# A change to a kernel

A Trainium2 kernel in Tile. Each change is traced through the code before it is run; then its result is given, and at the end why.

## The inputs

The reference program's inputs, by name, type and shape:

~~~text
L0_attn_x: float32 [8, 512, 256]
L0_attn_Wq: float32 [256, 256]
L0_attn_Wk: float32 [256, 256]
L0_attn_Wv: float32 [256, 256]
L0_attn_Wo: float32 [256, 256]
L0_attn_Wck: float32 [256, 16]
L0_attn_Wcv: float32 [256, 16]
L0_attn_Wg: float32 [16, 3]
L0_attn_bg: float32 [3]
L0_ffn_Wg: float32 [256, 1024]
L0_ffn_bg: float32 [1024]
L0_ffn_Wu: float32 [256, 1024]
L0_ffn_bu: float32 [1024]
L0_ffn_Wd: float32 [1024, 256]
L0_ffn_bd: float32 [256]
L0_ffn_Wq: float32 [256, 512]
L0_ffn_keys: float32 [4, 64, 2, 64]
L0_ffn_down_embed: float32 [1024, 256]
L0_ffn_up_embed: float32 [1024, 256]
~~~

## The kernel

This version passes the check below.

~~~python
import numpy as np
import ml_dtypes
import concourse.bass as bass
import concourse.tile as tile
from concourse import mybir
from concourse._compat import with_exitstack
F32 = mybir.dt.float32
BF16 = mybir.dt.bfloat16
U32 = mybir.dt.uint32
AF = mybir.ActivationFunctionType
ALU = mybir.AluOpType
AX = mybir.AxisListType
PSUM = bass.MemoryType.PSUM
P = 128
B, T, DM = 8, 512, 256
H, D = 16, 16
G = 16
NB = T // G
WIN = 32
NT = T // P
R = 4
TH = 2 * P
DCD = 1024
NEXP = 1024
NK = 64
PH = 4
KPH = 8
NX = NEXP // NK
EPS = 1e-5
D1 = D + 1
PVLAG = 2
OUT = -1.0e30
BIG = 3.0e38
HALF_BIG = 1.0e38
_CONST_COLS = [
    ("ident", P), ("any", 1), ("grp", 4), ("head4", H), ("rank", NK * KPH), ("x64", NX),
]
_BF_COLS = [
    ("identb", P), ("win", P + WIN), ("caus", P), ("causT", P), ("bandT", P), ("prevT", WIN),
    ("cmask", NT * NB), ("eA", P), ("eB", T),
]
def _offsets(cols):
    off, n = {}, 0
    for name, w in cols:
        off[name] = (n, n + w)
        n += w
    return off, n
_OFF, NCONST = _offsets(_CONST_COLS)
_BOFF, NBF = _offsets(_BF_COLS)
def shape_constants():
    p = np.arange(P)[:, None]
    q = np.arange(P)[None]
    c = np.zeros((P, NCONST), np.float32)
    m = np.zeros((P, NBF), np.float32)
    def put(name, v):
        a, b = _OFF[name]
        c[:, a:b] = v
    def putb(name, v):
        a, b = _BOFF[name]
        m[:, a:b] = v
    put("ident", np.eye(P))
    put("any", p >= G)
    put("grp", p // 32 == np.arange(4)[None])
    put("head4", p // NB == np.arange(H)[None] % 4)
    put("rank", (NK * np.arange(NK)[:, None] + np.arange(KPH)[None]).reshape(1, -1))
    put("x64", NK * np.arange(NX)[None])
    putb("identb", np.eye(P))
    back = p + WIN - np.arange(P + WIN)[None]
    putb("win", np.where((back >= 0) & (back <= WIN), 0.0, OUT))
    putb("caus", np.where(q <= p, 0.0, OUT))
    putb("causT", np.where(p <= q, 0.0, OUT))
    putb("bandT", np.where((q - p >= 0) & (q - p <= WIN), 0.0, OUT))
    putb("prevT", np.where(np.arange(WIN)[None] <= p % WIN, 0.0, OUT))
    pos = P * np.arange(NT)[None, :, None] + p[:, :, None]
    n = np.arange(NB)[None, None]
    low = -(1.0 + n / 128.0) * 2.0 ** 100
    putb("cmask", np.where(pos >= (n + 1) * G, 0.0, low).reshape(P, -1))
    r = np.arange(G)[:, None]
    a, b = _BOFF["eA"]
    m[:G, a:b] = (q % 32) - G == r
    a, b = _BOFF["eB"]
    m[:G, a:b] = (np.arange(T)[None] // G) % G == r
    return c, m.astype(ml_dtypes.bfloat16)
def bc(ap, axis, n):
    a = ap.unsqueeze(axis)
    shape = list(a.shape)
    shape[axis] = n
    return a.to_broadcast(shape)
def in_turns(*gens):
    live = [[g, n, 0] for g, n in gens if g is not None]
    while live:
        it = min(live, key=lambda e: (e[2] + 1) / e[1])
        it[2] += 1
        if next(it[0], StopIteration) is StopIteration:
            live.remove(it)
@with_exitstack
def tile_kernel(ctx, tc, x, wq32, wk32, wqT, wv, wo, wck, wcv, wga, bga, wg, bg, wu, bu, wd, bd,
                wpq, keysT, deT, ue, consts, constb, out):
    nc = tc.nc
    mm, vec, act, pool = nc.tensor.matmul, nc.vector, nc.scalar, nc.gpsimd
    cp = ctx.enter_context(tc.tile_pool(name="const", bufs=1))
    w1 = ctx.enter_context(tc.tile_pool(name="w1", bufs=1))
    w2 = ctx.enter_context(tc.tile_pool(name="w2", bufs=2))
    w3 = ctx.enter_context(tc.tile_pool(name="w3", bufs=3))
    w4 = ctx.enter_context(tc.tile_pool(name="w4", bufs=4))
    ps_s = ctx.enter_context(tc.tile_pool(name="ps_s", bufs=3, space=PSUM))
    ps_e = ctx.enter_context(tc.tile_pool(name="ps_e", bufs=2, space=PSUM))
    ps_a = ctx.enter_context(tc.tile_pool(name="ps_a", bufs=1, space=PSUM))
    ps_m = ctx.enter_context(tc.tile_pool(name="ps_m", bufs=2, space=PSUM))
    def pm(shape):
        return ps_m.tile(shape, F32, name="pm", tag="pm")
    def load_x(b):
        t = w2.tile([P, NT, DM], F32, name="xb", tag="xb")
        nc.sync.dma_start(out=t, in_=x[b].rearrange("(i p) d -> p i d", p=P))
        return t
    def weight(name, src, shape, dt=F32):
        t = cp.tile(shape, dt, name=name, tag=name)
        nc.sync.dma_start(out=t, in_=src)
        return t
    def chunks(ap):
        return ap.rearrange("(c p) n -> p c n", p=P)
    xb0 = load_x(0)
    cst = weight("cst", consts, [P, NCONST])
    cbf = weight("cbf", constb, [P, NBF], BF16)
    def const(name):
        a, b = _OFF[name]
        return cst[:, a:b]
    def bconst(name, rows=slice(0, P)):
        a, b = _BOFF[name]
        return cbf[rows, a:b]
    ident, identb = const("ident"), bconst("identb")
    cmask = bconst("cmask").rearrange("p (i n) -> p i n", n=NB)
    rankc = const("rank").rearrange("p (y j) -> p y j", j=KPH)
    wk_s = weight("wk_s", chunks(wk32), [P, 2, 512])
    wq_s = weight("wq_s", chunks(wq32), [P, 2, 512])
    wv_s = weight("wv_s", chunks(wv), [P, 2, DM])
    wga_s = weight("wga_s", wga, [P, 3])
    bga_s = weight("bga_s", bga.partition_broadcast(P), [P, 3])
    wqT_s = w1.tile([P, 2, DM], F32, name="wqT_s", tag="m")
    nc.sync.dma_start(out=wqT_s, in_=chunks(wqT))
    bdk = cp.tile([P, G, P], F32, name="bdk", tag="bdk")
    bdv = cp.tile([P, G, P], F32, name="bdv", tag="bdv")
    vec.memset(bdk, 0.0)
    pool.memset(bdv, 0.0)
    for j in range(4):
        nc.sync.dma_start(out=bdk[32 * j:32 * j + D, :, 32 * j:32 * j + D],
                          in_=wck.rearrange("(g d) e -> d g e", d=D))
    for h in range(8):
        nc.sync.dma_start(out=bdv[h * D:(h + 1) * D, :, h * D:(h + 1) * D],
                          in_=wcv.rearrange("(g d) e -> d g e", d=D))
    keys_s = cp.tile([P, 4, P], F32, name="keys_s", tag="keys_s")
    pool.memset(keys_s, 0.0)
    for p in range(2):
        for h in range(PH):
            r = (h % 2) * 64
            nc.sync.dma_start(out=keys_s[r:r + 64, 2 * p + h // 2, r:r + 64], in_=keysT[p, h])
    wpq_s = weight("wpq_s", chunks(wpq), [P, 2, 512])
    deT_s = weight("deT_s", chunks(deT), [P, 2, NEXP])
    wg_s = weight("wg_s", chunks(wg), [P, 2, DCD])
    wu_s = weight("wu_s", chunks(wu), [P, 2, DCD])
    bg_s = weight("bg_s", bg, [P, 8])
    bu_s = weight("bu_s", bu, [P, 8])
    wo_s = weight("wo_s", chunks(wo), [P, 2, DM])
    wd_s = weight("wd_s", chunks(wd), [P, 8, DM])
    ue_s = weight("ue_s", chunks(ue), [P, 8, DM])
    bd_s = weight("bd_s", bd.partition_broadcast(P), [P, DM])
    eps_s = cp.tile([P, 1], F32, name="eps_s", tag="eps_s")
    vec.memset(eps_s, EPS)
    v17 = cp.tile([P, NT, H, D1], F32, name="v17", tag="v17")
    pool.memset(v17[:, :, :, D:], 1.0)
    vl17 = cp.tile([P, NT - 1, H, D1], F32, name="vl17", tag="vl17")
    pool.memset(vl17, 0.0)
    vc17 = cp.tile([P, H, D1], F32, name="vc17", tag="vc17")
    pool.tensor_copy(vc17[:, :, D], const("head4"))
    lg = cp.tile([P, H, 4 + NB], F32, name="lg", tag="lg")
    vec.memset(lg[:, :, :4], BIG)
    ext = cp.tile([P, 3, 4, 4, 32], F32, name="ext", tag="ext")
    pool.memset(ext, 0.0)
    pw = pm([P, 2, 3])
    for c in range(2):
        for n in range(2):
            mm(pw[:, c, :], wqT_s[:, n, c * P:(c + 1) * P], wga_s, start=n == 0, stop=n == 1)
    wgq = cp.tile([P, 2, 3], F32, name="wgq", tag="wgq")
    act.activation(wgq, pw, AF.Copy, scale=1.0 / H)
    class Row:
        pass
    def layernorm(s):
        xb = s.xb
        mv = w2.tile([P, NT, 2], F32, name="mv", tag="mv")
        for i in range(NT):
            st = w2.tile([P, 6], F32, name="st", tag="st")
            vec.bn_stats(out=st, in_=xb[:, i, :])
            vec.bn_aggr(out=mv[:, i, :], in_=st)
        ve = w2.tile([P, NT], F32, name="ve", tag="ve")
        vec.tensor_scalar(ve, mv[:, :, 1], EPS, None, ALU.add)
        rs = w2.tile([P, NT], F32, name="rs", tag="rs")
        act.activation(rs, mv[:, :, 1], AF.Sqrt, bias=eps_s)
        vec.reciprocal(rs, rs)
        cor = w2.tile([P, NT], F32, name="cor", tag="cor")
        vec.tensor_tensor(cor, rs, rs, ALU.mult)
        vec.tensor_tensor(cor, cor, ve, ALU.mult)
        vec.tensor_scalar(cor, cor, -0.5, 1.5, ALU.mult, ALU.add)
        vec.tensor_tensor(rs, rs, cor, ALU.mult)
        yield
        s.xnT = w2.tile([P, 2, T], F32, name="xnT", tag="xnT")
        for i in range(NT):
            xn = w1.tile([P, DM], F32, name="xn", tag="xn")
            vec.tensor_scalar(xn, xb[:, i, :], mv[:, i, 0:1], rs[:, i:i + 1],
                              ALU.subtract, ALU.mult)
            pt = pm([P, 2, P])
            for c in range(2):
                nc.tensor.transpose(pt[:, c, :], xn[:, c * P:(c + 1) * P], ident)
            act.copy(s.xnT[:, :, i * P:(i + 1) * P], pt)
            yield
        pool.tensor_tensor(xb, xb, bc(bd_s, 1, NT), ALU.add)
        yield
    def prepare_keys(s):
        s.k32 = w2.tile([P, 4, T], F32, name="k32", tag="k32")
        for g in range(4):
            pt = pm([P, T])
            for kc in range(2):
                mm(pt, wk_s[:, kc, g * P:(g + 1) * P], s.xnT[:, kc, :], start=kc == 0, stop=False)
            mm(pt, bconst("eA", slice(0, G)), bconst("eB", slice(0, G)), start=False, stop=True)
            act.copy(s.k32[:, g, :], pt)
            yield
        pk = pm([P, 4, NB])
        kv = s.k32.rearrange("p q (n g) -> p q n g", g=G)
        for g in range(G):
            mm(pk, bdk[:, g, :], kv[:, :, :, g], start=g == 0, stop=g == G - 1)
        s.kcbd = w1.tile([P, 4, 4, NB], F32, name="kcbd", tag="kcbd")
        vec.tensor_tensor(s.kcbd, bc(pk, 2, 4), bc(bc(const("grp"), 1, 4), 3, NB), ALU.mult)
        pg = pm([P, NT, 3])
        for i in range(NT):
            for c in range(2):
                mm(pg[:, i, :], s.xnT[:, c, i * P:(i + 1) * P], wgq[:, c, :],
                   start=c == 0, stop=c == 1)
        gt = w2.tile([P, 3, NT], F32, name="gt", tag="gt")
        for n, br in enumerate((1, 2, 0)):
            vec.tensor_tensor(gt[:, n, :], pg[:, :, br], bga_s[:, br:br + 1].to_broadcast([P, NT]),
                              ALU.add)
        gm = w2.tile([P, NT], F32, name="gm", tag="gm")
        vec.tensor_tensor(gm, gt[:, 0, :], gt[:, 1, :], ALU.max)
        vec.tensor_tensor(gm, gm, gt[:, 2, :], ALU.max)
        vec.tensor_tensor(gt, gt, bc(gm, 1, 3), ALU.subtract)
        act.activation(gt, gt, AF.Exp)
        vec.tensor_tensor(gm, gt[:, 0, :], gt[:, 1, :], ALU.add)
        vec.tensor_tensor(gm, gm, gt[:, 2, :], ALU.add)
        vec.reciprocal(gm, gm)
        vec.tensor_tensor(gt, gt, bc(gm, 1, 3), ALU.mult)
        vec.tensor_tensor(gt[:, 2, 0:1], gt[:, 2, 0:1], const("any"), ALU.mult)
        s.gt = gt
        yield
    def prepare_values(s):
        vT = w1.tile([P, 2, T], F32, name="vT", tag="m")
        for c in range(2):
            pt = pm([P, T])
            for kc in range(2):
                mm(pt, wv_s[:, kc, c * P:(c + 1) * P], s.xnT[:, kc, :], start=kc == 0, stop=kc == 1)
            act.copy(vT[:, c, :], pt)
            yield
        pv = pm([P, 2, NB])
        vv = vT.rearrange("p c (n g) -> p c n g", g=G)
        for g in range(G):
            mm(pv, bdv[:, g, :], vv[:, :, :, g], start=g == 0, stop=g == G - 1)
        vcs = w1.tile([P, 2, 4, NB], F32, name="vcs", tag="sums")
        act.copy(vcs, bc(pv, 2, 4))
        pvt = pm([P, 2, P])
        for c in range(2):
            nc.tensor.transpose(pvt[:, c, :], vcs[:, c].rearrange("p j n -> p (j n)"), ident)
        vec.tensor_tensor(vc17[:, :, :D], pvt.rearrange("p c (h d) -> p (c h) d", d=D),
                          bc(const("head4"), 2, D), ALU.mult)
        yield
        for i2 in range(2):
            pt = pm([P, 2, DM])
            for i in range(2):
                at = (2 * i2 + i) * P
                for kc in range(2):
                    mm(pt[:, i, :], s.xnT[:, kc, at:at + P], wv_s[:, kc, :],
                       start=kc == 0, stop=kc == 1)
            act.copy(v17[:, 2 * i2:2 * i2 + 2, :, :D],
                     pt.rearrange("p i (h d) -> p i h d", d=D))
            for k in range(2 * i2, min(2 * i2 + 2, NT - 1)):
                for j in range(4):
                    nc.sync.dma_start(
                        out=vl17[32 * j:32 * j + 32, k].rearrange(
                            "p (g j) d -> p g j d", j=4)[:, :, j, :],
                        in_=v17[P - WIN:, k].rearrange("p (g j) d -> p g j d", j=4)[:, :, j, :])
            yield
    class Tile:
        def __init__(self, row, i):
            self.row, self.i = row, i
    def logits(t):
        s, i = t.row, t.i
        at = slice(i * P, (i + 1) * P)
        t.q32 = w2.tile([P, 4, P], F32, name="q32", tag="q32")
        pt = pm([P, 4, P])
        for g in range(4):
            for kc in range(2):
                mm(pt[:, g, :], wq_s[:, kc, g * P:(g + 1) * P], s.xnT[:, kc, at],
                   start=kc == 0, stop=kc == 1)
        act.activation(t.q32, pt, AF.Copy, scale=1.0 / 4.0)
        nk = i + 1
        nb = nk * (P // G)
        pc = pm([P, H, NB])
        for g in range(4):
            mm(pc[:, 4 * g:4 * g + 4, :].rearrange("p h n -> p (h n)"), t.q32[:, g, :],
               s.kcbd[:, g].rearrange("p h n -> p (h n)"), start=g == 0, stop=False,
               skip_group_check=True)
        mm(pc, identb, bc(cmask[:, i, :], 1, H), start=False, stop=True, skip_group_check=True)
        act.copy(lg[:, :, 4:], pc)
        yield
        t.bm = w2.tile([P, 4, 4, NB], F32, name="bm", tag="bm")
        t.ml = w2.tile([P, 4, 4], F32, name="ml", tag="ml")
        ng = 4 if i == 0 else 2 if i == 1 else 1
        wd_ = P if i == 0 else P + WIN
        lo = nk * P - wd_
        wmask = bc(bconst("win")[:, P + WIN - wd_:], 1, ng)
        late = []
        for g0 in range(0, 4, ng):
            for j in range(4):
                rows = slice(32 * j, 32 * j + D)
                sp = ps_s.tile([P, ng, nk * P], F32, name="s", tag="s")
                for g in range(ng):
                    mm(sp[:, g, :], t.q32[rows, g0 + g, :], s.k32[rows, g0 + g, :nk * P],
                       start=g == 0, stop=i > 0 and g == ng - 1, skip_group_check=True)
                if i == 0:
                    mm(sp, identb, bc(bconst("caus"), 1, ng), start=False, stop=True,
                       skip_group_check=True)
                vec.tensor_reduce(t.bm[:, g0:g0 + ng, j, :nb],
                                  sp.rearrange("p g (n e) -> p g n e", e=G), AX.X, ALU.max)
                mm(sp[:, :, lo:], identb, wmask, start=False, stop=True, skip_group_check=True)
                late.append((t.ml[:, g0:g0 + ng, j], sp[:, :, lo:]))
                if len(late) > 1:
                    vec.tensor_reduce(*late.pop(0), AX.X, ALU.max)
                yield
        vec.tensor_reduce(*late.pop(0), AX.X, ALU.max)
        yield
    def select(t):
        s, i = t.row, t.i
        nb = (i + 1) * (P // G)
        t8 = w2.tile([P, H, 8], F32, name="t8", tag="t8")
        for h in range(H):
            vec.max(out=t8[:, h, :], in_=lg[:, h, 4:4 + nb])
            if h % 4 == 3:
                yield
        mx = w2.tile([P, H], F32, name="mx", tag="mx")
        pool.tensor_copy(mx, t8[:, :, 0])
        t.ec = w1.tile([P, H, NB], F32, name="ec", tag="ec")
        vec.memset(t8[:, :, R:], BIG)
        mr = w1.tile([P, H, 4 + NB], F32, name="mr", tag="mr")
        for h in range(H):
            vec.match_replace(out=mr[:, h, :4 + nb], in_to_replace=t8[:, h, :],
                              in_values=lg[:, h, :4 + nb], imm_value=BIG)
            if h % 4 == 3:
                yield
        pool.tensor_tensor(t.ec, lg[:, :, 4:], bc(mx, 2, NB), ALU.subtract)
        sel = mr[:, :, 4:]
        vec.tensor_scalar(sel[:, :, :nb], sel[:, :, :nb], HALF_BIG, OUT, ALU.is_lt, ALU.mult)
        bmf = t.bm.rearrange("p g j n -> p (g j) n")
        vec.tensor_tensor(bmf[:, :, :nb], bmf[:, :, :nb], sel[:, :, :nb], ALU.add)
        ms = w2.tile([P, H], F32, name="ms", tag="ms")
        vec.tensor_reduce(ms, bmf[:, :, :nb], AX.X, ALU.max)
        yield
        for kk in range((nb + G - 1) // G):
            w = min(G, nb - G * kk)
            pool.tensor_tensor(ext[:, kk, :, :, G:G + w].rearrange("p g j n -> p (g j) n"),
                               sel[:, :, kk * G:kk * G + w], bc(ms, 2, w), ALU.subtract)
        pool.tensor_scalar(ext[:, 2, :, :, G:].rearrange("p g j n -> p (g j) n"),
                           bc(t.ml.rearrange("p g j -> p (g j)"), 2, G), -1.0, None, ALU.mult)
        yield
    def values(t):
        s, i = t.row, t.i
        nk = i + 1
        t.attnT = w3.tile([P, 2, P], F32, name="attnT", tag="attnT")
        qx = {}
        for v in ((0, 2) if i < 2 else (0, 1, 2)):
            pt = pm([P, 4, P])
            mm(pt, ident, t.q32, start=True, stop=False, skip_group_check=True)
            for g in range(4):
                mm(pt[:, g, :], ext[:, v, g].rearrange("p j n -> p (j n)"), ident,
                   start=False, stop=g == 3, skip_group_check=True)
            qx[v] = w3.tile([P, 4, P], F32, name="qx", tag="qx")
            act.copy(qx[v], pt)
            yield
        act.activation(t.ec, t.ec, AF.Exp)
        pt = pm([P, 4, P])
        for g in range(4):
            nc.tensor.transpose(pt[:, g, :],
                                t.ec[:, 4 * g:4 * g + 4, :].rearrange("p h n -> p (h n)"), ident)
        ecT = w1.tile([P, 4, P], F32, name="ecT", tag="ecT")
        act.copy(ecT, pt)
        yield
        wp = None
        if i:
            e = ps_e.tile([P, 4, WIN], F32, name="e", tag="e")
            for g in range(4):
                for j in range(4):
                    rows = slice(32 * j, 32 * j + 32)
                    mm(e[rows, g, :], s.k32[rows, g, i * P - WIN:i * P], qx[2][rows, g, :WIN],
                       start=g == 0, stop=False, skip_group_check=True,
                       tile_position=(32 * j, 32 * j))
            mm(e, identb, bc(bconst("prevT"), 1, 4), start=False, stop=True,
               skip_group_check=True)
            wp = w1.tile([P, 4, WIN], F32, name="wp", tag="wp")
            act.activation(wp, e, AF.Exp)
            yield
        for jp in range(2):
            acc = ps_a.tile([P, 3, 4, 2, D1], F32, name="acc", tag="acc")
            for g in range(4):
                mm(acc[:, 2, g].rearrange("p j d -> p (j d)"), ecT[64 * jp:64 * jp + 64, g, :],
                   vc17[64 * jp:64 * jp + 64, 4 * g + 2 * jp:4 * g + 2 * jp + 2, :].rearrange(
                       "p j d -> p (j d)"),
                   start=g == 0, stop=False, skip_group_check=True)
            pending = []
            def products(br, jj, k, wT):
                for g in range(4):
                    mm(acc[:, br, g, jj, :], wT[:, g, :], v17[:, k, 4 * g + 2 * jp + jj, :],
                       start=False, stop=False, skip_group_check=True)
            for jj in range(2):
                j = 2 * jp + jj
                rows = slice(32 * j, 32 * j + 32)
                for k in [*range(nk), None]:
                    kt = i if k is None else k
                    q = qx[2 if k is None else k // 2]
                    e = ps_e.tile([P, 4, P], F32, name="e", tag="e")
                    mask = bconst("bandT") if k is None else bconst("causT") if i == 0 else None
                    for g in range(4):
                        mm(e[:, g, :], s.k32[rows, g, kt * P:(kt + 1) * P], q[rows, g, :],
                           start=g == 0, stop=mask is None and g == 3, skip_group_check=True)
                    if mask is not None:
                        mm(e, identb, bc(mask, 1, 4), start=False, stop=True,
                           skip_group_check=True)
                    wT = w4.tile([P, 4, P], F32, name="wT", tag="wT")
                    act.activation(wT, e, AF.Exp)
                    pending.append((1 if k is None else 0, jj, kt, wT))
                    if len(pending) > PVLAG:
                        products(*pending.pop(0))
                    yield
            if i:
                for g in range(4):
                    h = 4 * g + 2 * jp
                    mm(acc[:WIN, 1, g].rearrange("p j d -> p (j d)"), wp[:, g, :],
                       vl17[:, i - 1, h:h + 2, :].rearrange("p h d -> p (h d)"),
                       start=False, stop=False, skip_group_check=True)
            while pending:
                products(*pending.pop(0))
                yield
            rz = w2.tile([P, 3, 8], F32, name="rz", tag="rzn")
            av = acc.rearrange("p b g j d -> p b (g j) d")
            vec.reciprocal(rz, av[:, :, :, D])
            vec.tensor_tensor(rz, rz, bc(s.gt[:, :, i], 2, 8), ALU.mult)
            at3 = w1.tile([P, 3, 8, D], F32, name="at3", tag="at3")
            vec.tensor_tensor(at3, av[:, :, :, :D], bc(rz, 3, D), ALU.mult)
            pa = pm([P, P])
            for br in range(3):
                mm(pa, at3[:, br].rearrange("p h d -> p (h d)"), ident, start=br == 0, stop=br == 2)
            act.copy(t.attnT[:, jp, :], pa)
            yield
    def route(t):
        xnT, i = t.row.xnT, t.i
        at = slice(i * P, (i + 1) * P)
        pqT = w1.tile([P, 4, P], F32, name="pqT", tag="pqT")
        pt = pm([P, 4, P])
        for c in range(4):
            for kc in range(2):
                mm(pt[:, c, :], wpq_s[:, kc, c * P:(c + 1) * P], xnT[:, kc, at],
                   start=kc == 0, stop=kc == 1)
        act.copy(pqT, pt)
        yield
        psim = pm([P, 512])
        for c in range(4):
            mm(psim[:, c * P:(c + 1) * P], pqT[:, c, :], keys_s[:, c, :], start=True, stop=True)
        sim = w1.tile([P, 2 * PH, NK], F32, name="sim", tag="sim")
        act.copy(sim, psim.rearrange("p (h k) -> p h k", k=NK))
        yield
        top = w1.tile([P, 2 * PH, KPH], F32, name="top", tag="top")
        ixu = w1.tile([P, 2 * PH, KPH], U32, name="ixu", tag="ixu")
        for h in range(2 * PH):
            vec.max(out=top[:, h, :], in_=sim[:, h, :])
            vec.max_index(out=ixu[:, h, :], in_max=top[:, h, :], in_values=sim[:, h, :])
            if h % 2 == 1:
                yield
        ix = w1.tile([P, 2 * PH, KPH], F32, name="ix", tag="ix")
        vec.tensor_copy(ix, ixu)
        sums = w1.tile([P, PH, KPH, KPH], F32, name="sums", tag="sums")
        vec.tensor_tensor(sums, bc(top[:, :PH, :], 3, KPH), bc(top[:, PH:, :], 2, KPH), ALU.add)
        best = w1.tile([P, PH, KPH], F32, name="best", tag="best")
        pick = w1.tile([P, PH, KPH, KPH], F32, name="pick", tag="pick")
        for h in range(PH):
            flat = sums[:, h].rearrange("p i j -> p (i j)")
            vec.max(out=best[:, h, :], in_=flat)
            vec.match_replace(out=pick[:, h].rearrange("p i j -> p (i j)"),
                              in_to_replace=best[:, h, :], in_values=flat, imm_value=BIG)
        vec.tensor_scalar(pick, pick, HALF_BIG, None, ALU.is_gt)
        yield
        cnt = w1.tile([P, PH, KPH], F32, name="cnt", tag="cnt")
        vec.tensor_reduce(cnt, pick, AX.X, ALU.add)
        et = w1.tile([P, 2 * PH, KPH], F32, name="et", tag="et")
        vec.tensor_tensor(et, top, bc(top[:, :, 0], 2, KPH), ALU.subtract)
        act.activation(et, et, AF.Exp)
        vec.tensor_tensor(sums, bc(et[:, :PH, :], 3, KPH), bc(et[:, PH:, :], 2, KPH), ALU.mult)
        vec.tensor_tensor(pick, pick, sums, ALU.mult)
        yield
        row = w1.tile([P, PH, KPH], F32, name="row", tag="row")
        vec.tensor_reduce(row, pick, AX.X, ALU.add)
        rz = w1.tile([P, PH], F32, name="rz", tag="rz")
        vec.tensor_reduce(rz, row, AX.X, ALU.add)
        vec.reciprocal(rz, rz)
        ed = w1.tile([P, PH, NK + NX], F32, name="ed", tag="ed")
        vec.tensor_tensor(ed[:, :, :NK], sim[:, PH:, :], bc(top[:, PH:, 0], 2, NK), ALU.subtract)
        vec.tensor_tensor(ed[:, :, NK:], sim[:, :PH, :NX], bc(top[:, :PH, 0], 2, NX), ALU.subtract)
        act.activation(ed, ed, AF.Exp)
        vec.tensor_tensor(ed[:, :, NK:], ed[:, :, NK:], bc(rz, 2, NX), ALU.mult)
        yield
        past = w1.tile([P, PH, KPH], F32, name="past", tag="past")
        vec.scalar_tensor_tensor(past, ix[:, :PH, :], float(NX), row, ALU.is_ge, ALU.mult)
        vec.tensor_tensor(past, past, bc(rz, 2, KPH), ALU.mult)
        last = w1.tile([P, 1], F32, name="last", tag="last")
        vec.tensor_reduce(last, past, AX.XY, ALU.add)
        yield
        xk = w1.tile([P, PH, KPH], F32, name="xk", tag="xk")
        vec.scalar_tensor_tensor(xk, ix[:, :PH, :], float(NK), cnt, ALU.mult, ALU.add)
        vec.tensor_scalar(xk, xk, -float(KPH), None, ALU.add)
        xd = w1.tile([P, PH, NX, KPH], F32, name="xd", tag="yd")
        vec.tensor_tensor(xd, bc(bc(const("x64"), 1, PH), 3, KPH), bc(xk, 2, NX), ALU.subtract)
        cx = w1.tile([P, PH, NX], F32, name="cx", tag="cx")
        vec.tensor_reduce(cx, xd, AX.X, ALU.min, apply_absolute_value=True)
        vec.tensor_scalar(cx, cx, -1.0, float(KPH), ALU.mult, ALU.add)
        yk = w1.tile([P, PH, KPH], F32, name="yk", tag="yk")
        vec.tensor_scalar(yk, ix[:, PH:, :], float(NK), None, ALU.mult)
        ry = w1.tile([P, PH, NK], F32, name="ry", tag="ry")
        yield
        t.gw = w1.tile([P, NEXP], F32, name="gw", tag="gw")
        for h in range(PH):
            yd = w1.tile([P, NK, KPH], F32, name="yd", tag="yd")
            vec.tensor_tensor(yd, rankc, bc(yk[:, h, :], 1, NK), ALU.subtract)
            vec.tensor_reduce(ry[:, h, :], yd, AX.X, ALU.min, apply_absolute_value=True)
            yield
            m = w1.tile([P, NX, NK], F32, name="m", tag="m")
            vec.tensor_tensor(m, bc(ry[:, h, :], 1, NX), bc(cx[:, h, :], 2, NK), ALU.is_lt)
            pool.tensor_tensor(m, m, bc(ed[:, h, :NK], 1, NX), ALU.mult)
            exb = bc(ed[:, h, NK:], 2, NK)
            g3 = t.gw.rearrange("p (x y) -> p x y", y=NK)
            if h == 0:
                pool.tensor_tensor(g3, m, exb, ALU.mult)
            else:
                pool.tensor_tensor(m, m, exb, ALU.mult)
                pool.tensor_tensor(g3, g3, m, ALU.add)
            yield
        pool.tensor_tensor(t.gw[:, NEXP - 1:], t.gw[:, NEXP - 1:], last, ALU.add)
        yield
    def experts(t):
        at = slice(t.i * P, (t.i + 1) * P)
        t.aT = w2.tile([P, 8, P], F32, name="aT", tag="aT")
        for e4 in range(2):
            pt = pm([P, 4, P])
            for ee in range(4):
                e = 4 * e4 + ee
                for kc in range(2):
                    mm(pt[:, ee, :], deT_s[:, kc, e * P:(e + 1) * P], t.row.xnT[:, kc, at],
                       start=kc == 0, stop=kc == 1)
            dst = t.aT[:, 4 * e4:4 * e4 + 4, :]
            act.activation(dst, pt, AF.Silu)
            yield
            pg = pm([P, 4, P])
            for ee in range(4):
                e = 4 * e4 + ee
                nc.tensor.transpose(pg[:, ee, :], t.gw[:, e * P:(e + 1) * P], ident)
            vec.tensor_tensor(dst, dst, pg, ALU.mult)
            yield
    def hidden(row, hf, hT, fs):
        cols = slice(hf * TH, (hf + 1) * TH)
        for f in fs:
            pt = pm([P, 2, TH])
            for n, w_s in enumerate((wg_s, wu_s)):
                for kc in range(2):
                    mm(pt[:, n, :], w_s[:, kc, f * P:(f + 1) * P], row.xnT[:, kc, cols],
                       start=kc == 0, stop=kc == 1)
            sg = w2.tile([P, TH], F32, name="sg", tag="sg")
            act.activation(sg, pt[:, 0, :], AF.Silu, bias=bg_s[:, f:f + 1])
            vec.scalar_tensor_tensor(hT[:, f, :], pt[:, 1, :], bu_s[:, f:f + 1], sg, ALU.add, ALU.mult)
            yield
    def project(t, hT):
        sub = slice((t.i % 2) * P, (t.i % 2 + 1) * P)
        po = pm([P, DM])
        prods = [(hT[:, f, sub], wd_s[:, f, :]) for f in range(8)]
        prods += [(t.aT[:, e, :], ue_s[:, e, :]) for e in range(8)]
        prods += [(t.attnT[:, c, :], wo_s[:, c, :]) for c in range(2)]
        for n, (l, r) in enumerate(prods):
            mm(po, l, r, start=n == 0, stop=n == len(prods) - 1)
        xt = t.row.xb[:, t.i, :]
        vec.tensor_tensor(xt, po, xt, ALU.add)
        nc.sync.dma_start(out=out[t.row.b, t.i * P:(t.i + 1) * P, :], in_=xt)
        yield
    def seq(*gens):
        for g in gens:
            if g is not None:
                yield from g
    rows, tiles = {}, {}
    hTs = {}
    def begin_row(b, xb):
        rows[b] = s = Row()
        s.b, s.xb = b, xb
        return s
    in_turns((layernorm(begin_row(0, xb0)), 1))
    in_turns((prepare_keys(rows[0]), 1))
    last = B * NT
    for n in range(last + 3):
        b, i = divmod(n, NT)
        if n < last:
            t = tiles[n] = Tile(rows[b], i)
        here = n < last
        m, part = n // 2 - 1, n % 2
        ffn = 0 <= m < last // 2
        if ffn and part == 0:
            hTs[m] = w1.tile([P, 8, TH], F32, name="hT", tag="hT")
        silu = seq(experts(tiles[n - 1]) if 0 <= n - 1 < last else None,
                   hidden(tiles[2 * m].row, m % 2, hTs[m], range(8)) if ffn and part == 0 else None)
        in_turns((logits(tiles[n]) if here else None, 2 + (4 if i == 0 else 8 if i == 1 else 16)),
                 (silu, 12 if part == 0 else 4))
        pre = None
        if i == 2 and b + 1 < B:
            pre = layernorm(begin_row(b + 1, xb_next))
        elif i == 3 and b + 1 < B:
            pre = prepare_keys(rows[b + 1])
        back = tiles.get(n - 1)
        vals = values(back) if back is not None else None
        in_turns((vals, 60), (select(tiles[n]) if here else None, 11),
                 (route(tiles[n]) if here else None, 18), (pre, 10),
                 (project(tiles[2 * m + part], hTs[m]) if ffn else None, 1))
        if i == 0 and here:
            in_turns((prepare_values(rows[b]), 1))
        if i == 1 and b + 1 < B:
            xb_next = load_x(b + 1)
def kernel(**inputs):
    import concourse.bacc as bacc
    from concourse.bass_utils import run_bass_kernel_spmd
    g = {k: np.asarray(v) for k, v in inputs.items()}
    def spread(w):
        o = np.zeros((DM, H, 32), np.float32)
        o[:, :, :D] = w.reshape(DM, H, D)
        return o.reshape(DM, H * 32)
    consts, constb = shape_constants()
    order = np.array([(4 * gg + 2 * jp + jj) * D + d for jp in range(2) for gg in range(4)
                      for jj in range(2) for d in range(D)])
    arrays = [
        ("x", g["L0_attn_x"]),
        ("wq", spread(g["L0_attn_Wq"])),
        ("wk", spread(g["L0_attn_Wk"])),
        ("wqT", g["L0_attn_Wq"].T),
        ("wv", g["L0_attn_Wv"]),
        ("wo", g["L0_attn_Wo"][order]),
        ("wck", g["L0_attn_Wck"]),
        ("wcv", g["L0_attn_Wcv"]),
        ("wga", np.tile(g["L0_attn_Wg"], (8, 1))),
        ("bga", g["L0_attn_bg"]),
        ("wg", g["L0_ffn_Wg"]),
        ("bg", g["L0_ffn_bg"].reshape(8, P).T),
        ("wu", g["L0_ffn_Wu"]),
        ("bu", g["L0_ffn_bu"].reshape(8, P).T),
        ("wd", g["L0_ffn_Wd"]),
        ("bd", g["L0_ffn_bd"]),
        ("wpq", g["L0_ffn_Wq"]),
        ("keysT", g["L0_ffn_keys"].transpose(2, 0, 3, 1)),
        ("deT", g["L0_ffn_down_embed"].T),
        ("ue", g["L0_ffn_up_embed"]),
        ("consts", consts),
        ("constb", constb),
    ]
    nc = bacc.Bacc("TRN2", target_bir_lowering=False, num_devices=1)
    ins, args = {}, []
    for name, a in arrays:
        a = np.ascontiguousarray(a)
        ins["in_" + name] = a
        args.append(nc.dram_tensor("in_" + name, a.shape, mybir.dt.from_np(a.dtype),
                                   kind="ExternalInput").ap())
    args.append(nc.dram_tensor("out_0", (B, T, DM), F32, kind="ExternalOutput").ap())
    with tile.TileContext(nc) as tc:
        tile_kernel(tc, *args)
    r = run_bass_kernel_spmd(nc, [ins], core_ids=[0])
    return r.results[0]["out_0"]
~~~

## The check

Each version is built for the chip and then run in the instruction-level simulator with its race detector on. The run must end, and the outputs must be finite and agree with the reference within bounds. A version can fail by a data race, a semaphore race, a deadlock, NaN or inf, wrong values, a read of memory that it has not written, or a refusal by the build. The simulator fills memory that was never written with NaN and refuses most reads of bytes that still belong to an earlier tile. Tile gives a tile its slot at its first write; tiles of one tag take their slots in the order in which the code first writes them, while other ready work may be reordered; a deadlock over slots is found when the kernel is built.

## Change 1, to the kernel above

~~~diff
--- before.py
+++ after.py
@@ -27,8 +27,6 @@
 KPH = 8
 NX = NEXP // NK
 EPS = 1e-5
-D1 = D + 1
-PVLAG = 2
 OUT = -1.0e30
 BIG = 3.0e38
 HALF_BIG = 1.0e38
@@ -103,8 +101,8 @@
     w2 = ctx.enter_context(tc.tile_pool(name="w2", bufs=2))
     w3 = ctx.enter_context(tc.tile_pool(name="w3", bufs=3))
     w4 = ctx.enter_context(tc.tile_pool(name="w4", bufs=4))
-    ps_s = ctx.enter_context(tc.tile_pool(name="ps_s", bufs=3, space=PSUM))
-    ps_e = ctx.enter_context(tc.tile_pool(name="ps_e", bufs=2, space=PSUM))
+    ps_s = ctx.enter_context(tc.tile_pool(name="ps_s", bufs=2, space=PSUM))
+    ps_e = ctx.enter_context(tc.tile_pool(name="ps_e", bufs=3, space=PSUM))
     ps_a = ctx.enter_context(tc.tile_pool(name="ps_a", bufs=1, space=PSUM))
     ps_m = ctx.enter_context(tc.tile_pool(name="ps_m", bufs=2, space=PSUM))
     def pm(shape):
@@ -138,12 +136,12 @@
     bga_s = weight("bga_s", bga.partition_broadcast(P), [P, 3])
     wqT_s = w1.tile([P, 2, DM], F32, name="wqT_s", tag="m")
     nc.sync.dma_start(out=wqT_s, in_=chunks(wqT))
-    bdk = cp.tile([P, G, P], F32, name="bdk", tag="bdk")
+    bdk = cp.tile([P, G, 4 * D], F32, name="bdk", tag="bdk")
     bdv = cp.tile([P, G, P], F32, name="bdv", tag="bdv")
     vec.memset(bdk, 0.0)
     pool.memset(bdv, 0.0)
     for j in range(4):
-        nc.sync.dma_start(out=bdk[32 * j:32 * j + D, :, 32 * j:32 * j + D],
+        nc.sync.dma_start(out=bdk[32 * j:32 * j + D, :, j * D:(j + 1) * D],
                           in_=wck.rearrange("(g d) e -> d g e", d=D))
     for h in range(8):
         nc.sync.dma_start(out=bdv[h * D:(h + 1) * D, :, h * D:(h + 1) * D],
@@ -166,12 +164,15 @@
     bd_s = weight("bd_s", bd.partition_broadcast(P), [P, DM])
     eps_s = cp.tile([P, 1], F32, name="eps_s", tag="eps_s")
     vec.memset(eps_s, EPS)
-    v17 = cp.tile([P, NT, H, D1], F32, name="v17", tag="v17")
-    pool.memset(v17[:, :, :, D:], 1.0)
-    vl17 = cp.tile([P, NT - 1, H, D1], F32, name="vl17", tag="vl17")
-    pool.memset(vl17, 0.0)
-    vc17 = cp.tile([P, H, D1], F32, name="vc17", tag="vc17")
-    pool.tensor_copy(vc17[:, :, D], const("head4"))
+    v32 = cp.tile([P, NT, H, 32], F32, name="v32", tag="v32")
+    pool.memset(v32, 0.0)
+    pool.memset(v32[:, :, :, D:D + 1], 1.0)
+    vl32 = cp.tile([P, NT - 1, 4, 32], F32, name="vl32", tag="vl32")
+    vc32 = cp.tile([P, H, 32], F32, name="vc32", tag="vc32")
+    pool.memset(vc32, 0.0)
+    pool.tensor_copy(vc32[:, :, D], const("head4"))
+    kct = cp.tile([P, 4, 32], F32, name="kct", tag="kct")
+    pool.memset(kct, 0.0)
     lg = cp.tile([P, H, 4 + NB], F32, name="lg", tag="lg")
     vec.memset(lg[:, :, :4], BIG)
     ext = cp.tile([P, 3, 4, 4, 32], F32, name="ext", tag="ext")
@@ -223,12 +224,19 @@
             mm(pt, bconst("eA", slice(0, G)), bconst("eB", slice(0, G)), start=False, stop=True)
             act.copy(s.k32[:, g, :], pt)
             yield
-        pk = pm([P, 4, NB])
+        pk = pm([P, 4 * D])
         kv = s.k32.rearrange("p q (n g) -> p q n g", g=G)
         for g in range(G):
-            mm(pk, bdk[:, g, :], kv[:, :, :, g], start=g == 0, stop=g == G - 1)
+            for q in range(4):
+                mm(pk[32 * q:32 * q + 32, :], kv[:, q, :, g], bdk[:, g, :], start=g == 0,
+                   stop=g == G - 1, skip_group_check=True, tile_position=(0, 32 * q))
+        act.copy(kct[:, :, :D], pk.rearrange("p (j d) -> p j d", d=D))
+        yield
+        pkt = pm([P, 4, NB])
+        nc.tensor.transpose(pkt.rearrange("p q n -> p (q n)"), kct.rearrange("p j d -> p (j d)"),
+                            ident)
         s.kcbd = w1.tile([P, 4, 4, NB], F32, name="kcbd", tag="kcbd")
-        vec.tensor_tensor(s.kcbd, bc(pk, 2, 4), bc(bc(const("grp"), 1, 4), 3, NB), ALU.mult)
+        vec.tensor_tensor(s.kcbd, bc(pkt, 2, 4), bc(bc(const("grp"), 1, 4), 3, NB), ALU.mult)
         pg = pm([P, NT, 3])
         for i in range(NT):
             for c in range(2):
@@ -267,7 +275,7 @@
         pvt = pm([P, 2, P])
         for c in range(2):
             nc.tensor.transpose(pvt[:, c, :], vcs[:, c].rearrange("p j n -> p (j n)"), ident)
-        vec.tensor_tensor(vc17[:, :, :D], pvt.rearrange("p c (h d) -> p (c h) d", d=D),
+        vec.tensor_tensor(vc32[:, :, :D], pvt.rearrange("p c (h d) -> p (c h) d", d=D),
                           bc(const("head4"), 2, D), ALU.mult)
         yield
         for i2 in range(2):
@@ -277,14 +285,13 @@
                 for kc in range(2):
                     mm(pt[:, i, :], s.xnT[:, kc, at:at + P], wv_s[:, kc, :],
                        start=kc == 0, stop=kc == 1)
-            act.copy(v17[:, 2 * i2:2 * i2 + 2, :, :D],
+            act.copy(v32[:, 2 * i2:2 * i2 + 2, :, :D],
                      pt.rearrange("p i (h d) -> p i h d", d=D))
             for k in range(2 * i2, min(2 * i2 + 2, NT - 1)):
                 for j in range(4):
                     nc.sync.dma_start(
-                        out=vl17[32 * j:32 * j + 32, k].rearrange(
-                            "p (g j) d -> p g j d", j=4)[:, :, j, :],
-                        in_=v17[P - WIN:, k].rearrange("p (g j) d -> p g j d", j=4)[:, :, j, :])
+                        out=vl32[32 * j:32 * j + 32, k],
+                        in_=v32[P - WIN:, k].rearrange("p (g j) d -> p g j d", j=4)[:, :, j, :])
             yield
     class Tile:
         def __init__(self, row, i):
@@ -309,7 +316,7 @@
         mm(pc, identb, bc(cmask[:, i, :], 1, H), start=False, stop=True, skip_group_check=True)
         act.copy(lg[:, :, 4:], pc)
         yield
-        t.bm = w2.tile([P, 4, 4, NB], F32, name="bm", tag="bm")
+        t.bm = w1.tile([P, 4, 4, NB], F32, name="bm", tag="bm")
         t.ml = w2.tile([P, 4, 4], F32, name="ml", tag="ml")
         ng = 4 if i == 0 else 2 if i == 1 else 1
         wd_ = P if i == 0 else P + WIN
@@ -328,12 +335,20 @@
                        skip_group_check=True)
                 vec.tensor_reduce(t.bm[:, g0:g0 + ng, j, :nb],
                                   sp.rearrange("p g (n e) -> p g n e", e=G), AX.X, ALU.max)
+                if ng == 1:
+                    junk = w1.tile([P, P + WIN], BF16, name="junk", tag="junk")
+                    vec.tensor_tensor_reduce(out=junk, in0=sp[:, 0, lo:], in1=bconst("win"),
+                                             scale=1.0, scalar=-BIG, op0=ALU.add, op1=ALU.max,
+                                             accum_out=t.ml[:, g0, j:j + 1])
+                    yield
+                    continue
                 mm(sp[:, :, lo:], identb, wmask, start=False, stop=True, skip_group_check=True)
                 late.append((t.ml[:, g0:g0 + ng, j], sp[:, :, lo:]))
                 if len(late) > 1:
                     vec.tensor_reduce(*late.pop(0), AX.X, ALU.max)
                 yield
-        vec.tensor_reduce(*late.pop(0), AX.X, ALU.max)
+        for a in late:
+            vec.tensor_reduce(*a, AX.X, ALU.max)
         yield
     def select(t):
         s, i = t.row, t.i
@@ -387,8 +402,30 @@
         for g in range(4):
             nc.tensor.transpose(pt[:, g, :],
                                 t.ec[:, 4 * g:4 * g + 4, :].rearrange("p h n -> p (h n)"), ident)
-        ecT = w1.tile([P, 4, P], F32, name="ecT", tag="ecT")
+        ecT = w2.tile([P, 4, P], F32, name="ecT", tag="acs")
         act.copy(ecT, pt)
+        yield
+        pc = pm([P, 4, P])
+        for j in range(4):
+            for g in range(4):
+                mm(pc[32 * g:32 * g + 32, j, :], vc32[:, 4 * g + j, :], ecT[:, g, :],
+                   start=j == 0, stop=j == 3, skip_group_check=True, tile_position=(0, 32 * g))
+        acs = w2.tile([P, 4, P], F32, name="acs", tag="acs")
+        act.copy(acs, pc)
+        yield
+        def by_token(acs, dst, gates):
+            pt = pm([P, 4, 4, 32])
+            for a in range(4):
+                nc.tensor.transpose(pt[:, a].rearrange("p g d -> p (g d)"), acs[:, a, :], ident)
+            rz = w2.tile([P, 16], F32, name="rz", tag="rzn")
+            vec.reciprocal(rz, pt.rearrange("p a g d -> p (a g) d")[:, :, D])
+            n = gates.shape[1]
+            rv = rz.rearrange("p (b c) -> p b c", b=n)
+            vec.tensor_tensor(rv, rv, bc(gates, 2, 16 // n), ALU.mult)
+            vec.tensor_tensor(dst, pt.rearrange("p a g d -> p (a g) d")[:, :, :D], bc(rz, 2, D),
+                              ALU.mult)
+        atc = w1.tile([P, 16, D], F32, name="atc", tag="atc")
+        by_token(acs, atc, s.gt[:, 2, i:i + 1])
         yield
         wp = None
         if i:
@@ -405,55 +442,63 @@
             act.activation(wp, e, AF.Exp)
             yield
         for jp in range(2):
-            acc = ps_a.tile([P, 3, 4, 2, D1], F32, name="acc", tag="acc")
-            for g in range(4):
-                mm(acc[:, 2, g].rearrange("p j d -> p (j d)"), ecT[64 * jp:64 * jp + 64, g, :],
-                   vc17[64 * jp:64 * jp + 64, 4 * g + 2 * jp:4 * g + 2 * jp + 2, :].rearrange(
-                       "p j d -> p (j d)"),
-                   start=g == 0, stop=False, skip_group_check=True)
+            acc = ps_a.tile([P, 2, 2, P], F32, name="acc", tag="acc")
+            first = [True] * 4
+            def products(br, kt, wTs):
+                for jj, wT in enumerate(wTs):
+                    for g in range(4):
+                        mm(acc[32 * g:32 * g + 32, br, jj, :], v32[:, kt, 4 * g + 2 * jp + jj, :],
+                           wT[:, g, :], start=first[g], stop=False, skip_group_check=True,
+                           tile_position=(0, 32 * g))
+                        first[g] = False
+            def products_before(jj):
+                rows = slice(64 * jp + 32 * jj, 64 * jp + 32 * jj + 32)
+                for g in range(4):
+                    mm(acc[32 * g:32 * g + 32, 1, jj, :WIN], vl32[rows, i - 1, g, :],
+                       wp[rows, g, :], start=False, stop=False, skip_group_check=True,
+                       tile_position=(64 * jp + 32 * jj, 32 * g))
             pending = []
-            def products(br, jj, k, wT):
+            done = 0
+            for k in [*range(nk), None]:
+                kt = i if k is None else k
+                q = qx[2 if k is None else k // 2]
+                es = [ps_e.tile([P, 4, P], F32, name="e", tag="e") for _ in range(2)]
+                mask = bconst("bandT") if k is None else bconst("causT") if i == 0 else None
                 for g in range(4):
-                    mm(acc[:, br, g, jj, :], wT[:, g, :], v17[:, k, 4 * g + 2 * jp + jj, :],
-                       start=False, stop=False, skip_group_check=True)
-            for jj in range(2):
-                j = 2 * jp + jj
-                rows = slice(32 * j, 32 * j + 32)
-                for k in [*range(nk), None]:
-                    kt = i if k is None else k
-                    q = qx[2 if k is None else k // 2]
-                    e = ps_e.tile([P, 4, P], F32, name="e", tag="e")
-                    mask = bconst("bandT") if k is None else bconst("causT") if i == 0 else None
-                    for g in range(4):
-                        mm(e[:, g, :], s.k32[rows, g, kt * P:(kt + 1) * P], q[rows, g, :],
+                    for jj in range(2):
+                        rows = slice(64 * jp + 32 * jj, 64 * jp + 32 * jj + 32)
+                        mm(es[jj][:, g, :], s.k32[rows, g, kt * P:(kt + 1) * P], q[rows, g, :],
                            start=g == 0, stop=mask is None and g == 3, skip_group_check=True)
+                wTs = []
+                for e in es:
                     if mask is not None:
                         mm(e, identb, bc(mask, 1, 4), start=False, stop=True,
                            skip_group_check=True)
                     wT = w4.tile([P, 4, P], F32, name="wT", tag="wT")
                     act.activation(wT, e, AF.Exp)
-                    pending.append((1 if k is None else 0, jj, kt, wT))
-                    if len(pending) > PVLAG:
-                        products(*pending.pop(0))
-                    yield
-            if i:
-                for g in range(4):
-                    h = 4 * g + 2 * jp
-                    mm(acc[:WIN, 1, g].rearrange("p j d -> p (j d)"), wp[:, g, :],
-                       vl17[:, i - 1, h:h + 2, :].rearrange("p h d -> p (h d)"),
-                       start=False, stop=False, skip_group_check=True)
+                    wTs.append(wT)
+                pending.append((1 if k is None else 0, kt, wTs))
+                if len(pending) > 1:
+                    products(*pending.pop(0))
+                    if i and done < 2:
+                        products_before(done)
+                    done += 1
+                yield
             while pending:
                 products(*pending.pop(0))
+                if i and done < 2:
+                    products_before(done)
+                done += 1
                 yield
-            rz = w2.tile([P, 3, 8], F32, name="rz", tag="rzn")
-            av = acc.rearrange("p b g j d -> p b (g j) d")
-            vec.reciprocal(rz, av[:, :, :, D])
-            vec.tensor_tensor(rz, rz, bc(s.gt[:, :, i], 2, 8), ALU.mult)
-            at3 = w1.tile([P, 3, 8, D], F32, name="at3", tag="at3")
-            vec.tensor_tensor(at3, av[:, :, :, :D], bc(rz, 3, D), ALU.mult)
+            acs = w2.tile([P, 4, P], F32, name="acs", tag="acs")
+            act.copy(acs, acc.rearrange("p b j q -> p (b j) q"))
+            at2 = w1.tile([P, 2, 2, 4 * D], F32, name="at2", tag="at2")
+            by_token(acs, at2.rearrange("p b j (g d) -> p (b j g) d", d=D), s.gt[:, 0:2, i])
             pa = pm([P, P])
-            for br in range(3):
-                mm(pa, at3[:, br].rearrange("p h d -> p (h d)"), ident, start=br == 0, stop=br == 2)
+            for br in range(2):
+                mm(pa, at2[:, br].rearrange("p j d -> p (j d)"), ident, start=br == 0, stop=False)
+            mm(pa, atc[:, 8 * jp:8 * jp + 8, :].rearrange("p h d -> p (h d)"), ident, start=False,
+               stop=True)
             act.copy(t.attnT[:, jp, :], pa)
             yield
     def route(t):
@@ -576,7 +621,7 @@
                 for kc in range(2):
                     mm(pt[:, n, :], w_s[:, kc, f * P:(f + 1) * P], row.xnT[:, kc, cols],
                        start=kc == 0, stop=kc == 1)
-            sg = w2.tile([P, TH], F32, name="sg", tag="sg")
+            sg = w1.tile([P, TH], F32, name="sg", tag="sg")
             act.activation(sg, pt[:, 0, :], AF.Silu, bias=bg_s[:, f:f + 1])
             vec.scalar_tensor_tensor(hT[:, f, :], pt[:, 1, :], bu_s[:, f:f + 1], sg, ALU.add, ALU.mult)
             yield
@@ -625,7 +670,7 @@
             pre = prepare_keys(rows[b + 1])
         back = tiles.get(n - 1)
         vals = values(back) if back is not None else None
-        in_turns((vals, 60), (select(tiles[n]) if here else None, 11),
+        in_turns((vals, 16 + 2 * i), (select(tiles[n]) if here else None, 11),
                  (route(tiles[n]) if here else None, 18), (pre, 10),
                  (project(tiles[2 * m + part], hTs[m]) if ffn else None, 1))
         if i == 0 and here:
@@ -641,8 +686,8 @@
         o[:, :, :D] = w.reshape(DM, H, D)
         return o.reshape(DM, H * 32)
     consts, constb = shape_constants()
-    order = np.array([(4 * gg + 2 * jp + jj) * D + d for jp in range(2) for gg in range(4)
-                      for jj in range(2) for d in range(D)])
+    order = np.array([(4 * gg + 2 * jp + jj) * D + d for jp in range(2) for jj in range(2)
+                      for gg in range(4) for d in range(D)])
     arrays = [
         ("x", g["L0_attn_x"]),
         ("wq", spread(g["L0_attn_Wq"])),
~~~

### Trace

1. Hunks in order.
- `D1`, `PVLAG` removed; `ps_s` 3→2 bufs, `ps_e` 2→3.
- `bdk` narrows to [P,G,64]; its DMA writes columns `j*D`.
- `v17/vl17/vc17` become `v32/vl32/vc32`, 32 wide; new `kct`; `vl32` has no memset.
- `pk` is [P,64] by quadrant, copied to `kct`, transposed to `pkt`.
- The DMA fills `vl32[32j:32j+32,k]`.
- `bm`, `sg` move to `w1`.
- `ng == 1` uses `tensor_tensor_reduce` with `junk`.
- `values`: `ecT` on tag `acs`, new `pc`, `by_token`, `atc`, transposed `acc`, `products_before`, paired `es`, `at2`.
- Turn weight `16 + 2 * i`; host `order` becomes jp, jj, gg.

2. PSUM banks: 2+3+1+2 = 8. `acc` is 2·2·128·4 = 2048 B, one bank; `pc` and the `by_token` tile are 2048 B each.

3. Does SBUF still fit? Bytes per partition.
- `cp`: cst 2660→2688, cbf 2688, wk+wq 8192, wv 2048, wga+bga 64, bdk 4096, bdv 8192, keys 2048, wpq 4096, deT/wg/wu/wd/ue 40960, bg+bu 64, wo 2048, bd 1024, eps 32, v32 8192, vl32 1536, vc32 2048, kct 512, lg 2304, ext 6144, wgq 32: 99008.
- `w1`: m 4096, xn 1024, kcbd 2048, sums 1024, ec 2048, mr 2304, bm 2048, junk 320, atc 1024, wp 512, at2 1024, pqT 2048, sim 2048, top/ixu/ix/et 1024, best 128, pick 1024, cnt/row/past/xk/yk 640, rz+last 64, ed 1280, yd 2048, cx 256, ry 1024, gw 4096, hT 8192, sg 1024: 42368.
- `w2` per buffer: xb 4096, xnT 4096, k32 8192, q32 2048, acs 2048, aT 4096, t8 512, ml/mx/ms/rzn 256, gt 64, six of 32 = 192: 25600, doubled 51200.
- `w3` 3·(1024+2048) = 9216; `w4` 8192.
- Total 209984 against about 208 KiB = 212992, the usable size in the Trainium skill page "SBUF — State Buffer". About 3000 B remain. The passing version sums to about 209500, so growth is near 500 B.

4. Compressed keys. `kv[:, q, :, g]` is [128,32] stationary, `bdk[:, g, :]` [128,64] moving, output [32,64] at partition 32q, matching `tile_position=(0, 32 * q)`. For g=0 all four q carry `start`. The Trainium skill page "PSUM — Partial Sum Buffer" says a start clears bits only on the quadrants written, so the four groups are independent. `kct[(q n), j, 16:]` stays zero from its memset. The transpose gives `pkt[(j,d32),(q,n)]`, the old `pk` layout with zero padding rows. The `eA/eB` rows of `k32` meet zero rows of `bdk`.

5. `vl32` without a memset: j=0..3 cover 128 partitions, k=0,1,2 cover all three slots, all 4×32 elements, before `values` of tile 1. The source `v32` is fully defined by its memset. Head 4g+j lands on rows 32j.

6. Can `ps_s` with two slots lock? For i=0: `sp`0 joins `late`; `sp`1 takes slot 2 and its trip pops reduce 0; `sp`2 then finds a free slot. At most two are live. For i≥2 each `sp` is read at once and `late` is empty, which `for a in late` tolerates. `sp[:, 0, lo:]` is 160 wide (i=2: lo=224; i=3: lo=352), like `win` and `junk`; one PSUM input only. With add then max and `scalar=-BIG` as seed, `ml` is the masked maximum; the builder's definition of `tensor_tensor_reduce` is left out, and the Trainium skill does not say.

7. `bm` in one slot: written in `logits(n)`, last read in `select(n)`, before `logits(n+1)` in code order. `sg` is read immediately after its write.

8. Compressed branch. `ecT[:, g, :]` rows are (h,n); `vc32[:, 4g+j, :]` is nonzero only on rows with p//32 == j, column 16 included. `start=j == 0` per quadrant; j=1..3 write disjoint columns with clear bits and overwrite. `pc[(g,d), j, q]`; `by_token` yields `atc[token, (j g), d]`. The denominator contains exp(0) since `mx` is the maximum. Gate `gt[:, 2, i:i+1]`: n=1, broadcast [P,1,16]. Tag `acs`, two slots: `ecT`, then `acs` (ecT already read), then one per jp, each consumed before the next-but-one.

9. Paired scores. For g=0..3, `es[0]` takes row tile 64jp and `es[1]` row tile 64jp+32; both are live, so banks differ. Three slots: trip k=1 needs a second slot, freed by the Exp of trip 0, which precedes it in code. `wT`, four slots: trip 0 uses 2, trip 1 uses 2 and pops trip 0; trip 2 reuses those. No cycle.

10. `acc` flags: the first `products` (br=0, jj=0) starts each quadrant once; other (br,jj) columns overwrite first and then add. For i=1 the trips are k=0,1,None: pops give `products(0,0)`, `products_before(0)`, then `products(0,1)`, `products_before(1)`, then the band product adds onto columns `:WIN`. Both jj are covered for every i≥1.

11. Row tiles into `acc`. The PSUM page warns that TensorE writes from different row tiles of one tiling mode into one bank and quadrant collide. `products_before(0)` writes with row tile 64jp, K=32; `products_before(1)` with row tile 64jp+32, same bank, same quadrants. Is anything between them? In code, eight K=128 matmuls of `products` into the same bank and eight score matmuls that themselves use row group 64jp. Before each K=32 write stands a full-row matmul, whose rows include that group. The Trainium skill page "TensorE: Matmul & The Clock Gate" states matmuls start and end in program order, and weight loads overlap only when row groups differ. The full-row matmul between the two therefore separates them, provided the scheduler keeps it there. Nothing printed forces that with a wait: `products_before(1)` depends on `wp`, `vl32` and the start of each quadrant, and its columns `[1,1,:WIN]` overlap neither `products(0,…)` nor `products_before(0)`. A conflict is possible under reordering, not certain; the split by `done` spaces them in code order.

12. Output order. `acs` axis a=(br,jj); `at2` is (b j g) d, matching (a g); gates n=2 over `gt[:, 0:2, i]`, 8 entries each. `atc[:, 8jp:8jp+8]` is j=2jp,2jp+1 by g, so rows of `pa` run jj, g, d, as the new `order` does. Denominators come from column 16, set to 1 in `v32`.

13. Interleaving of `pm`: each tile in `values`, `by_token` and `prepare_keys` is read before its `yield`, so the new turn weight opens no slot cycle. `prepare_values(b)` still follows `values` of the previous row's last tile, and `kcbd` is rewritten after `logits` of i=3.

14. No fault is certain. The riskiest new access is `products_before`, 32-row tiles writing the `acc` bank; `if i and done < 2: products_before(done)` places one call per pop, behind full-row matmuls. A bank conflict there ranks first among possible faults, then a refusal of `tensor_tensor_reduce` or of space. The forecast is a pass.

Verdict before the run: it passes the check (chance of passing: 62 in 100).

### Result

The version failed with a data race.

~~~text
PsumBankConflict: PSUM bank conflict (core 0): PE WRITE(acc_1413) and the earlier PE WRITE(acc_1413) both use PSUM bank 5, partitions 0-31, and nothing orders them: the earlier instruction is PE instruction #578 and engine PE is only synchronized with PE instructions through #569. PSUM collision: two Tensor Engine matmuls from different row tiles (stationary operands at SBUF partitions 0 and 32, tiling mode 32x32) write the same PSUM bank quadrant (partitions 0-31 and 0-31) without ordering. The PE array runs different row tiles of one tiling mode concurrently; on trn2 this is NRT error 1004 (PSUM_COLLISION) at 4 or more fp32 columns per matmul and silently wrong sums at 1-2 columns.
Prior Instruction I-1469 :  PE Matmult wait:S[DMAHW0_49]>=96 out=[dt.float32@acc_1413_set+256:[[512, 32], [1, 32]]] in=[dt.float32@wp_1401_set:[[128, 32], [1, 32]], dt.float32@vl32_151_set:[[384, 32], [1, 32]]] start_tensor_calc=False stop_tensor_calc=False tile_size=(32, 32) tile_position=(0, 0) 
Current Instruction I-1510 :  PE Matmult wait:S[DMAHW1_49]>=96 out=[dt.float32@acc_1413_set+384:[[512, 32], [1, 32]]] in=[dt.float32@wp_1401_set+4096:[[128, 32], [1, 32]], dt.float32@vl32_151_set+12288:[[384, 32], [1, 32]]] start_tensor_calc=False stop_tensor_calc=False tile_size=(32, 32) tile_position=(32, 0) 
~~~

## Trying a fix

Step 11 found this fault: the prior instruction, tile_position=(0, 0), is `products_before(0)` writing acc at +256; the current one, (32, 0), is `products_before(1)` at +384. Both lie in bank 5, partitions 0-31, and PE is synchronized only through #569, before #578.

~~~diff
--- before.py
+++ after.py
@@ -169,4 +169,6 @@
     pool.memset(v32[:, :, :, D:D + 1], 1.0)
     vl32 = cp.tile([P, NT - 1, 4, 32], F32, name="vl32", tag="vl32")
+    wpz = cp.tile([P, 4, 4, WIN], F32, name="wpz", tag="wpz")
+    pool.memset(wpz, 0.0)
     vc32 = cp.tile([P, H, 32], F32, name="vc32", tag="vc32")
     pool.memset(vc32, 0.0)
@@ -428,5 +430,4 @@
         by_token(acs, atc, s.gt[:, 2, i:i + 1])
         yield
-        wp = None
         if i:
             e = ps_e.tile([P, 4, WIN], F32, name="e", tag="e")
@@ -439,6 +440,7 @@
             mm(e, identb, bc(bconst("prevT"), 1, 4), start=False, stop=True,
                skip_group_check=True)
-            wp = w1.tile([P, 4, WIN], F32, name="wp", tag="wp")
-            act.activation(wp, e, AF.Exp)
+            for j in range(4):
+                rows = slice(32 * j, 32 * j + 32)
+                act.activation(wpz[rows, j, :, :], e[rows, :, :], AF.Exp)
             yield
         for jp in range(2):
@@ -453,9 +455,8 @@
                         first[g] = False
             def products_before(jj):
-                rows = slice(64 * jp + 32 * jj, 64 * jp + 32 * jj + 32)
                 for g in range(4):
-                    mm(acc[32 * g:32 * g + 32, 1, jj, :WIN], vl32[rows, i - 1, g, :],
-                       wp[rows, g, :], start=False, stop=False, skip_group_check=True,
-                       tile_position=(64 * jp + 32 * jj, 32 * g))
+                    mm(acc[32 * g:32 * g + 32, 1, jj, :WIN], vl32[:, i - 1, g, :],
+                       wpz[:, 2 * jp + jj, g, :], start=False, stop=False,
+                       skip_group_check=True, tile_position=(0, 32 * g))
             pending = []
             done = 0
~~~

Every write to `acc` now spans all 128 rows, so no two row tiles meet there. `wpz` is zero outside the own 32 rows of each head, so the sums stay the same. It adds 2048 bytes and drops 512; a recount with wider constants gives 211808 of about 212992. Remaining risks are that margin and values after the point where the first run stopped, chiefly `tensor_tensor_reduce`. Chance of passing: 77 in 100.

The patched version passed the check.

The run confirms that acc no longer meets the conflict and that the version passes in the simulator; the patched version was not run on a chip. It cures the fault: `products_before` now has row position 0 throughout, and zeros in `wpz` keep the sums. Given up are the 32-row matmuls of that branch, one Exp instead of four, and 1536 bytes. The other printed matmuls from differing row tiles of one tiling mode go to separate banks or quadrants, or reuse a bank only after the wait for the reads of the tile that held it.

## Why change 1 failed

The Trainium skill page "PSUM — Partial Sum Buffer" gives the rule: software must synchronise different row tiles of one tiling mode that write one bank and quadrant; disjoint columns do not help. The old kernel contracted all 128 rows, `wp[:, g, :]` against zero-filled `vl17`.

On a chip, overlap gives error 1004 at 32 columns; whether matmuls issued between the two prevent overlap was not run.

The trace in hindsight. Step 11 found the pair and let it go: "The full-row matmul between the two therefore separates them, provided the scheduler keeps it there." It took program order of matmul starts and ends as synchronisation. The PSUM page that the step cites demands software synchronisation between row tiles of one tiling mode. The step itself admitted "Nothing printed forces that with a wait". Its "possible under reordering, not certain" was false as well: Tile keeps TensorE writes to one bank of a tile in queue order, so the full-row matmuls stayed between `products_before(0)`, the prior write in the message, and `products_before(1)`, the current one, and the pair was still reported. Step 14 still wrote "No fault is certain", though `done < 2` only spaces the calls in code.

Step 11 also miscounted: four of the eight score matmuls use row group 64jp, four use 64jp+32. In step 3, `cst` is 677·4 = 2708 B (padded 2720) and `cbf` 1472·2 = 2944 B, giving 210272, still fitting. Counted the same way, the version before the change takes 211040 B, not "about 209500", so the change frees 768 B where step 3 says "growth is near 500 B". The lesser suspects, `tensor_tensor_reduce` and space, were not faults: the patched version keeps the first and adds 1536 B.

To carry over. When a change gives matmuls differing row tiles, by the partitions at which their SBUF operands start, list every pair from different row tiles of one tiling mode that writes the same PSUM bank and quadrant. Count a pair as ordered only by a real wait or an explicit drain, not by disjoint columns or by other matmuls written between them.
